# A change to a kernel

A Trainium2 kernel in raw Bass. Each change is traced through the code before it is run; then its result is given, and at the end why.

## The inputs

The reference program's inputs, by name, type and shape:

~~~text
x: float32 [6250, 128]
src: int32 [100000]
dst: int32 [100000]
edge_attr_128: float32 [100000, 128]
edge_type_8: int32 [100000]
L0_gnn_W: float32 [128, 128]
L0_gnn_b: float32 [128]
L0_gnn_We: float32 [128, 128]
L0_gnn_be: float32 [128]
L1_gnn_q_w: float32 [128, 128]
L1_gnn_q_b: float32 [128]
L1_gnn_k_w: float32 [128, 128]
L1_gnn_v_w: float32 [128, 128]
L1_gnn_out_w: float32 [128, 128]
L1_gnn_out_b: float32 [128]
L1_gnn_g1: float32 [128]
L1_gnn_b1: float32 [128]
L1_gnn_lin1_w: float32 [512, 128]
L1_gnn_lin1_b: float32 [512]
L1_gnn_lin2_w: float32 [128, 512]
L1_gnn_lin2_b: float32 [128]
L1_gnn_g2: float32 [128]
L1_gnn_b2: float32 [128]
L2_gnn_W1: float32 [8, 128, 256]
L2_gnn_root1: float32 [128, 256]
L2_gnn_b1: float32 [256]
L2_gnn_W2: float32 [8, 256, 128]
L2_gnn_root2: float32 [256, 128]
L2_gnn_b2: float32 [128]
L3_gnn_Wq: float32 [128, 128]
L3_gnn_bq: float32 [128]
L3_gnn_Wk: float32 [128, 128]
L3_gnn_bk: float32 [128]
L3_gnn_Wv: float32 [128, 128]
L3_gnn_bv: float32 [128]
L3_gnn_Wskip: float32 [128, 128]
L3_gnn_bskip: float32 [128]
L3_gnn_Wgate: float32 [256, 128]
L3_gnn_Wfuse: float32 [128, 128]
~~~

## The kernel

This version passes the check below. Parts that the changes do not touch are left out, as marked.

~~~python
from contextlib import ExitStack
import concourse.bass as bass
from concourse import mybir
P = 128
D = 128
N = 6250
E = 100000
NW = 50
NP = NW * P
REST = N - (N // P) * P
LASTW = N // P
T = 832
TB = 7
TA = TB * P
# ... lines 15 to 17 left out
S = 16
NS = T // S
# ... lines 20 to 30 left out
class Chain:
    def __init__(self, eng, sem):
        self.eng, self.sem, self.n = eng, sem, 0
    def step(self, ins):
        ins.then_inc(self.sem, 1)
        self.n = self.n + 1
        self.eng.wait_ge(self.sem, self.n)
class Semaphores:
    def __init__(self, nc):
        self.nc, self.out = nc, []
# ... lines 41 to 47 left out
            def _(pool):
                nc.clear_and_free_semaphores(out)
        self.out = []
def windows_of(nc, g, engine, first, count=4, at=TA, top=NW - 1):
    _, values = nc.values_load_multi_w_load_instructions(
        g.rows[0:1, bass.ds(first + at, count)], engines=(engine,), min_val=0, max_val=top,
        skip_runtime_bounds_check_because="tile_tables clamps every entry to this range")
    return values
def window_of(nc, g, engine, k):
    _, values = nc.values_load_multi_w_load_instructions(
        g.rows[0:1, bass.ds(k + 2 * TA, 1)], engines=(engine,), min_val=0, max_val=NW - 1,
        skip_runtime_bounds_check_because="the survey ranks the windows 0 to NW - 1")
    return values[0]
# ... lines 61 to 64 left out
class Stage:
    def __init__(self, nc, name):
        self.nc, self.name, self.ctx = nc, name, ExitStack()
    def __enter__(self):
        return self
    def __exit__(self, *a):
        self.ctx.close()
    def sb(self, name, shape, dt=F32):
        return self.ctx.enter_context(self.nc.sbuf_tensor(f"{self.name}_{name}", shape, dt))
    def ps(self, name, shape=(P, 512), dt=F32):
        return self.ctx.enter_context(self.nc.psum_tensor(f"{self.name}_{name}", list(shape), dt))
# ... lines 76 to 83 left out
        dsti, part = st.sb("dsti", [EP, EC], I32), st.sb("part", [EP, EC], I32)
# ... lines 85 to 87 left out
        first = st.sb("first", [P, NW + 1])
# ... lines 89 to 99 left out
        pf, ps = st.ps("pf"), st.ps("ps")
        x_rest, x_in, pairs_in, dst_in, src_in, copied, padf = (
            sem("sv_" + k) for k in ("x_rest", "x_in", "pairs_in", "dst_in", "src_in", "copied", "padf"))
        dv, fell, flagged, counted, counts_in, totalled = (
            sem("sv_" + k) for k in ("dv", "fell", "flagged", "counted", "counts_in", "totalled"))
# ... lines 105 to 145 left out
            def _(pe):
                pe.wait_ge(fell, 1)
                nc.tensor.matmul(pf[0:1, 0:1], falls[:, :], g.ones[0:CP, 0:1], start=True, stop=True).then_inc(flagged, 1)
                pe.wait_ge(counted, 1)
                nc.tensor.matmul(ps[:, 0:NW + 1], g.ones[0:EP, :], below[:, :],
                                 start=True, stop=True).then_inc(counts_in, 1)
# ... lines 152 to 240 left out
def tables(nc, g, sem, a, early, scratch):
    W = 16
    GR = EC // W
    B8 = TB + 1
    K = NW // 5
    EVEN, LAY = 24, 30
    with Stage(nc, "od") as od:
        si, part = od.sb("si", [EP, EC], I32), od.sb("part", [EP, EC], I32)
# ... lines 249 to 259 left out
        less, var, rstd, shift = (st.sb(k, [P, NW]) for k in ("less", "var", "rstd", "shift"))
# ... lines 261 to 263 left out
        ps = st.ps("ps")
        pt = [st.ps("pt0"), st.ps("pt1")]
# ... lines 266 to 463 left out
    S = 4
# ... lines 465 to 467 left out
        part = st.sb("part", [EP, EC], I32)
        digit, mask, run, pos, ones = (st.sb(k, [EP, EC]) for k in ("digit", "mask", "run", "pos", "ones"))
        posi = st.sb("posi", [EP, EC], I32)
        count, total, base = (st.sb(k, [EP, P]) for k in ("count", "total", "base"))
        before = st.sb("before", [EP, EP])
        pay_s, idx_s = st.sb("pay_s", [EP, S, 4], I32), st.sb("idx_s", [EP, S], I32)
        frow = st.sb("frow", [EP, S, D])
        ps, pb = st.ps("ps"), st.ps("pb")
        pld, numbered, counted, mm, placed, staged, passed, out = (
            sem("so" + k) for k in ("_pld", "_numbered", "_counted", "_mm", "_placed", "_staged", "_passed", "_out"))
        sent = [[sem(f"so_sent{k}{s}") for s in range(S)] for k in range(2)]
# ... lines 479 to 593 left out
class Nodes:
    def __init__(self, nc, g, sem, st, name, weights, biases, transposed, scale, queries):
        self.nc, self.g, self.queries, self.scale = nc, g, queries, scale
        self.weights, self.biases, self.transposed = weights, biases, transposed
        self.w, self.bias = st.sb("w", [P, 3 * D]), st.sb("bias", [P, 3 * D])
# ... lines 599 to 610 stand in the diff
    def x_of(self, v):
        return self.g.x[:, bass.ds(v * D, D)]
    def query_of(self, v):
        return self.queries[:, bass.ds(v * D, D)]
    def load(self, sp):
        for k in range(3):
            sp.dma_start(self.w[:, k * D:(k + 1) * D], self.weights[k]).then_inc(self.ld, 16)
            if self.biases[k] is not None:
                sp.dma_start(self.bias[:, k * D:(k + 1) * D], self.biases[k].partition_broadcast(P)).then_inc(self.ld, 16)
    def prepare(self, dve):
# ... lines 621 to 623 left out
        for k in range(3):
            if self.biases[k] is None:
                nc.vector.memset(self.bias[:, k * D:(k + 1) * D], 0.0)
        dve.wait_ge(self.ld, 16 * self.loads)
        c.step(nc.vector.tensor_scalar(self.w[:, 2 * D:], self.w[:, 2 * D:], self.scale, None, ALU.mult))
        nc.vector.tensor_scalar(self.bias[:, 2 * D:], self.bias[:, 2 * D:], self.scale, None,
# ... lines 630 to 637 stand in the diff
        sp.dma_start(self.g.stash_d[:, bass.ds(v * D + NP, D)], self.hc[:, :]).then_inc(self.h_kept, 16)
    def store(self, sp, k):
        v = self.window(mybir.EngineType.SP, k)
        sp.wait_ge(self.biased, k + 1)
        sp.dma_start(self.g.pair_d[bass.ds(v * P, P), :], self.vk[:, :]).then_inc(self.stored, 16)
    def land(self, sp):
        for one in (self.x_kept, self.h_kept, self.stored):
            sp.wait_ge(one, 16 * NW)
    def stats(self, act, k):
        nc = self.nc
        v = self.window(mybir.EngineType.Activation, k)
        act.nop(nofuse=True)
# ... lines 650 to 654 left out
        act.nop(nofuse=True)
# ... lines 656 to 658 left out
        nc.scalar.activation(self.rstd[:, :], self.var[:, :], ACT.Sqrt, bias=self.eps[:, :],
                             scale=1.0 / D).then_inc(self.rooted, 1)
    def scales(self, dve, k):
        nc = self.nc
        dve.wait_ge(self.rooted, k + 1)
# ... lines 664 to 674 stand in the diff
    def turn(self, pe, k):
        pe.wait_ge(self.normed, k + 1)
        self.nc.tensor.transpose(self.pt[:, 0:D], self.hc[:, :], self.g.ident[:, :]).then_inc(self.turned, 1)
    def move(self, act, k):
        act.wait_ge(self.turned, k + 1)
        self.nc.scalar.copy(self.ht[:, :], self.pt[:, 0:D]).then_inc(self.moved, 1)
    def project(self, pe, k, first=False):
        pe.wait_ge(self.moved, k + 1)
# ... lines 683 to 687 left out
    def add_bias(self, dve, k, first=False):
# ... lines 689 to 696 left out
def gather_nodes(nc, g, sem, name, table, index, coef, weights, biases, scale, queries):
    R = 32
    G = 4
    B = 6
    V = 4
    with Stage(nc, name) as st:
        rows = st.sb("rows", [P, R, D])
        sel = st.sb("sel", [P, V, G, P])
        ps = [st.ps(f"ps{b}") for b in range(B)]
        nodes = Nodes(nc, g, sem, st, name, weights, biases, False, scale, queries)
        gathered = [sem(f"{name}_g{r}") for r in range(R // G)]
        sel_made, summed, added = sem(name + "_sel"), sem(name + "_summed"), sem(name + "_added")
        with nc.Block() as block:
            @block.gpsimd
            def _(pool):
                for t in range(MOST):
                    n = t // G
                    if t >= R and t % G == 0:
                        pool.wait_ge(summed, t - R + G)
                    pool.indirect_dma_start(rows[:, t % R, :], None, table, bass.IndirectOffsetOnAxis(index[:, t:t + 1], 0)) \
                        .then_inc(gathered[n % (R // G)], 16)
# ... lines 718 to 730 stand in the diff
            def _(act):
                act.wait_ge(nodes.ready, 1)
                for k in range(NW):
                    act.wait_ge(added, min(S * (k + 3) + 12, T))
# ... lines 735 to 758 left out
            def _(dve):
# ... lines 760 to 780 left out
                for n in range(T // G):
                    i, q = n // (S // G), n % (S // G)
                    if n + 2 < T // G:
                        make_sel(n + 2)
                    for s in range(G):
# ... lines 786 to 796 stand in the diff
    B = 4
    H = 8
    N1 = T // R
    W0 = 2 * D + RELS
    WARM = 6
    acc, table = g.acc0, g.node_d
    DVE_, ACT_, SP_ = mybir.EngineType.DVE, mybir.EngineType.Activation, mybir.EngineType.SP
    with Stage(nc, "l0e") as st:
        rows = st.sb("rows", [P, R, 2 * D])
# ... lines 806 to 811 left out
        deg, both, part, more, has = (st.sb("deg", [P, 1]), st.sb("both", [P, 2]), st.sb("part", [P, 2]), st.sb("more", [P, 1]),
                                      st.sb("has", [P, 1]))
# ... lines 814 to 817 left out
        rstd, shift = st.sb("rstd", [P, 1]), st.sb("shift", [P, 1])
        junk, hc, ht = st.sb("junk", [P, D]), st.sb("hc", [P, D]), st.sb("ht", [P, D])
        vk, prod = st.sb("vk", [P, 2 * D]), st.sb("prod", [P, D])
        ps = [st.ps(f"ps{b}") for b in range(B)]
# ... lines 822 to 836 left out
        def cols(v, n=D):
            return bass.ds(v * n, n)
        with nc.Block() as block:
            @block.gpsimd
            def _(pool):
                for t in range(T):
                    if t >= R and t % G == 0:
                        pool.wait_ge(summed, t - R + G)
                    pool.indirect_dma_start(rows[:, t % R, 0:D], None, table,
                                            bass.IndirectOffsetOnAxis(g.src_i[:, t:t + 1], 0)).then_inc(gathered[t % R], 16)
            @block.sync
            def _(sp):
                def keep_x(k):
                    if here(k):
                        v = window_of(nc, g, SP_, k)
                        sp.wait_ge(x_done, k + 1)
                        sp.dma_start(g.stash_d[:, cols(v)], g.x[:, cols(v)]).then_inc(x_kept, 16)
# ... lines 854 to 858 left out
                def store(k):
                    if here(k):
                        v = window_of(nc, g, SP_, k)
                        sp.wait_ge(halved, k + 1)
                        sp.dma_start(g.pair_d[bass.ds(v * P, P), :], vk[:, :]).then_inc(stored, 16)
# ... lines 864 to 940 left out
                def move(k):
                    act.wait_ge(turned, k + 1)
                    reach(act, projected, k)
                    reach(act, ht_kept, 16 * k)
                    nc.scalar.copy(ht[:, :], ph[:, 0:D]).then_inc(moved, 1)
# ... lines 946 to 998 left out
                def turn(k):
                    pe.wait_ge(normed, k + 1)
                    reach(pe, moved, k)
                    nc.tensor.transpose(ph[:, 0:D], hc[:, :], g.ident[:, :]).then_inc(turned, 1)
# ... lines 1003 to 1037 left out
                def add(t, s, w):
                    dve.wait_ge(summed, t + 1)
                    reach(dve, added, t)
                    one = acc[:, bass.ds(w * W0, W0)]
                    nc.vector.tensor_tensor(one, one, ps[s][:, 0:W0], ALU.add).then_inc(added, 1)
# ... lines 1043 to 1148 left out
def after_first(nc, g, sem):
    W0 = 2 * D + RELS
    acc3 = g.acc0[:, :].rearrange("p (w f) -> p w f", f=W0)
    with Stage(nc, "l0b") as st:
        pc = st.ps("pc")
        dv, restored, lined = (sem("l0b_" + k) for k in ("dv", "restored", "lined"))
        with nc.Block() as block:
            @block.tensor
            def _(pe):
                pe.wait_ge(restored, 1)
                nc.tensor.matmul(pc[:, 0:NS], g.ones[0:1, :], g.dloc[0:1, 0:T:S], start=True, stop=True).then_inc(lined, 1)
            @block.vector
            def _(dve):
                c = Chain(dve, dv)
                late = slice((TB - 1) * P, TB * P)
                nc.vector.tensor_copy(g.dloc[:, late], g.late[:, 0, :]).then_inc(restored, 1)
                nc.vector.tensor_reduce(g.deg[:, :], acc3[:, :, 2 * D:], X, ALU.add)
                nc.vector.tensor_copy(g.src_i[:, late], g.late_src[:, :])
                c.step(nc.vector.tensor_copy(g.rel[:, late], g.late[:, 1, :]))
                nc.vector.tensor_copy(g.count[:, :].rearrange("p (w f) -> p w f", f=RELS), acc3[:, :, 2 * D:])
                nc.vector.scalar_tensor_tensor(g.msg_i[:, :], g.src_i[:, :], float(RELS), g.rel[:, :], ALU.mult, ALU.add)
# ... lines 1170 to 1176 stand in the diff
    R = 48
# ... lines 1178 to 1184 stand in the diff
        wide = st.sb("wide", [P, 2, S, P])
        sel = st.sb("sel", [P, V, G, P])
        ve = st.sb("ve", [P, V, G, aw])
# ... lines 1188 to 1191 left out
        both = st.sb("both", [P, 2 * P])
# ... lines 1193 to 1197 left out
        join = st.sb("join", [P, 2, P])
        top = st.sb("top", [P, P])
# ... lines 1200 to 1209 left out
        ps = [st.ps(f"ps{b}") for b in range(3)]
        px = pb[:, 2 * P:4 * P].rearrange("p (k s h) -> p k s h", k=2, h=HS)
# ... lines 1212 to 1223 left out
        with nc.Block() as block:
            @block.gpsimd
            def _(pool):
                for t in range(MOST):
# ... lines 1228 to 1230 left out
                    pool.indirect_dma_start(rows[:, t % R, :], None, g.pair_d,
# ... lines 1232 to 1237 stand in the diff
                        sp.wait_ge(selt_made, s - 1)
                    sp.dma_start(local[:, b, :], g.local_d[s * S * P:(s + 1) * S * P].partition_broadcast(P)) \
                        .then_inc(local_in[b], 16)
                    if s >= 2:
                        sp.wait_ge(fell, s - 1)
                        if first:
                            sp.wait_ge(firsts, s - 1)
                    sp.dma_start(mask[:, b, :, :].rearrange("p k e -> p (k e)"), g.mask_d[s * P:(s + 1) * P, :]) \
# ... lines 1246 to 1251 stand in the diff
                def look_up(n):
                    if n % GS == 0:
                        held["ws"] = windows_of(nc, g, mybir.EngineType.PE, n * G, S)
                    ws = held["ws"][n % GS * G:n % GS * G + G]
# ... lines 1256 to 1295 left out
                def sum_up(t):
# ... lines 1297 to 1301 left out
                    if t >= 6 and t % 2 == 0:
                        pe.wait_ge(added, t - 4)
# ... lines 1304 to 1309 stand in the diff
                    b = s - 1
                    here = 0 <= b < NS
                    if here:
# ... lines 1313 to 1318 stand in the diff
                    if here:
                        hand_back(b)
                    if s < NS:
# ... lines 1322 to 1324 left out
                        turn_weights(b)
# ... lines 1326 to 1331 stand in the diff
                    if s < NS:
                        turn_scores(s)
# ... lines 1334 to 1339 stand in the diff
                    act.wait_ge(selt_made, s + 1)
                    if s >= 2:
                        act.wait_ge(looked, GS * (s - 1))
                    nc.scalar.copy(wide[:, s % 2, :, :], selt[:, s % 2, :, :]).then_inc(widened, 1)
# ... lines 1344 to 1363 left out
                def put_beside(n):
# ... lines 1365 to 1369 left out
                    if first:
                        ins = nc.scalar.copy(ve[:, n % V, :, D:].rearrange("p i (k h) -> p i k h", k=2),
                                             weights[:, b % 2, :, k:k + G, :].rearrange("p k i h -> p i k h"))
                    else:
                        ins = nc.scalar.copy(ve[:, n % V, :, D:], weights[:, b % 2, 0, k:k + G, 0:heads])
                    ins.then_inc(beside, 1)
                act.wait_ge(set_up, 1)
# ... lines 1377 to 1388 stand in the diff
                def make_selt(s):
# ... lines 1390 to 1508 left out
                def add(t):
# ... lines 1510 to 1514 left out
                    if t % S == 0:
                        dve.wait_ge(scaled, 2 * (t // S) + 2)
                    if t >= 1:
                        dve.wait_ge(added, t)
                    part = acc[:, bass.ds(w * aw, aw)]
                    nc.vector.tensor_tensor(part, part, slot(t), ALU.add).then_inc(added, 1)
                nc.vector.memset(over[:, 0:1], FAR)
                nc.vector.memset(back[:, :], FAR)
                nc.vector.memset(scores[:, :, :], 0.0)
# ... lines 1524 to 1532 stand in the diff
                        scan_forward(b)
                    if has_z:
                        add(S * z + 8)
                    if has_b:
# ... lines 1537 to 1547 stand in the diff
                        add(S * z + 10)
                    if has_a:
# ... lines 1550 to 1555 stand in the diff
                    if has_a:
# ... lines 1557 to 1561 left out
                    if has_b:
# ... lines 1563 to 1568 stand in the diff
                    if has_a:
# ... lines 1570 to 1591 left out
                    if has_b:
                        add(S * b + 1)
                        weigh(GS * b + 2)
                        add(S * b + 2)
# ... lines 1596 to 1601 stand in the diff
    K = FF // P
    G = 4
    NG = -(-NW // G)
    PARTS = [0, 4, 16, 28, 40, NW]
# ... lines 1606 to 1610 left out
            acc = sacc.sb("acc", [P, NW * AW])
# ... lines 1612 to 1618 left out
                top, mx, den = (sd.sb(k, [P, NW, H]) for k in ("top", "mx", "den"))
# ... lines 1620 to 1643 left out
                def cols(k):
                    lo, hi = of_group(k)
                    return slice(lo * D, hi * D), (hi - lo) * D
# ... lines 1647 to 1724 left out
                        def mix(k):
                            pe.wait_ge(moved, k + 1)
                            if k >= 2:
                                pe.wait_ge(taken, k - 1)
                            nc.tensor.matmul(po[k % 2][:, 0:cols(k)[1]], ow[:, :], zt[:, k % 2, 0:cols(k)[1]],
                                             start=True, stop=True).then_inc(mixed, 1)
# ... lines 1731 to 1874 left out
def gather_relations(nc, g, sem, name, table, index, width, acc, a):
    R = 16
    G = 4
    B = 5
    LAG = 3
    K3 = 3 * RELS
    with Stage(nc, name) as st:
        rows = st.sb("rows", [P, R, width])
# ... lines 1883 to 1888 left out
        ps = [st.ps(f"ps{b}") for b in range(B)]
        pn = st.ps("pn")
        pt, pm = st.ps("pt"), st.ps("pm")
        pr = pt[:, HID:HID + D]
        w, root, bias = st.sb("w", [P, 2, RELS, D]), st.sb("root", [P, 2, D]), st.sb("bias", [P, D])
        hc, ht = st.sb("hc", [P, HID]), st.sb("ht", [P, 2, HID])
# ... lines 1895 to 1897 left out
        dv, split, selt_made, counted, marked, weighed, coef_made, sel_made, summed, added = (
            sem(f"{name}_{k}") for k in ("dv", "split", "selt", "counted", "marked", "weighed", "coef", "sel", "summed",
                                         "added"))
        ld, picked, turned, moved, rooted, mult, taken, biased, rtaken = (
            sem(f"{name}_{k}") for k in ("ld", "picked", "turned", "moved", "rooted", "mult", "taken", "biased", "rtaken"))
        stored = [sem(f"{name}_stored{b}") for b in range(2)]
        with nc.Block() as block:
            @block.gpsimd
            def _(pool):
                for t in range(MOST):
                    if t >= R and t % G == 0:
                        pool.wait_ge(summed, t - R + G)
                    pool.indirect_dma_start(rows[:, t % R, :], None, table,
                                            bass.IndirectOffsetOnAxis(index[:, t:t + 1], 0)).then_inc(gathered[t % R], 16)
            @block.sync
            def _(sp):
                def store(k):
                    v = window_of(nc, g, mybir.EngineType.SP, k)
                    sp.wait_ge(taken, 2 * k + 2)
                    sp.dma_start(g.msg2_d[bass.ds(v * P, P), :], msg[:, k % 2, :]).then_inc(stored[k % 2], 16)
# ... lines 1918 to 2040 left out
                def add(t, w):
                    dve.wait_ge(summed, t + 1)
                    if t >= 1:
                        dve.wait_ge(added, t)
                    part = acc[:, bass.ds(w * width, width)]
                    nc.vector.tensor_tensor(part, part, ps[t % B][:, 0:width], ALU.add).then_inc(added, 1)
# ... lines 2047 to 2099 left out
def layer2(nc, g, sem, a):
    with Stage(nc, "l2") as st:
        acc = st.sb("acc", [P, NW * HID])
        with Stage(nc, "l2a") as s1:
            W = 5
            K = NW // W
            x3 = g.x[:, :].rearrange("p (w f) -> p w f", f=D)
            w, root, bias = s1.sb("w", [P, RELS, HID]), s1.sb("root", [P, HID]), s1.sb("bias", [P, HID])
            ht = s1.sb("ht", [P, 2, D])
# ... lines 2109 to 2147 left out
                    def move(v):
                        act.wait_ge(turned, v + 1)
                        if v >= 2:
                            act.wait_ge(mult, 4 * (v - 1))
                        nc.scalar.copy(ht[:, v % 2, :], pt[v % 2][:, 0:D]).then_inc(moved, 1)
# ... lines 2153 to 2176 left out
                    def turn(v):
                        pe.wait_ge(normed, v + 1)
                        if v >= 2:
                            pe.wait_ge(moved, v - 1)
                        nc.tensor.transpose(pt[v % 2][:, 0:D], g.h[:, v * D:(v + 1) * D], g.ident[:, :]).then_inc(turned, 1)
# ... lines 2182 to 2235 left out
def layer3(nc, g, sem, a, out):
    H = 2
    AW = D + H
    with Stage(nc, "l3") as st:
        acc = st.sb("acc", [P, NW * AW])
        with Stage(nc, "l3t") as tables:
            queries = tables.sb("queries", [P, NP])
            gather_nodes(nc, g, sem, "l2f", g.msg2_d.rearrange("n (r f) -> (n r) f", r=RELS), g.msg_i, g.coef,
# ... lines 2244 to 2399 stand in the diff
    with ExitStack() as ctx:
        sem = Semaphores(nc)
        def sb(name, shape, dt=F32):
            return ctx.enter_context(nc.sbuf_tensor(name, shape, dt))
# ... lines 2404 to 2406 left out
        g.ident, g.ones = sb("ident", [P, P]), sb("ones", [P, P])
        g.xh = sb("xh", [P, 2 * NP])
# ... lines 2409 to 2415 left out
        g.rows = sb("rows", [1, 2 * TA + P], I32)
        g.deg = sb("deg", [P, NW])
        g.count = sb("count", [P, NW * RELS])
        g.rows_d = nc.dram_tensor("rows_d", (1, 2 * TA + P), I32, kind="Internal").ap()
        g.keys_d = nc.dram_tensor("keys_d", (P + T * P + P,), F32, kind="Internal").ap()
        g.node_d = nc.dram_tensor("node_d", (NP, D), F32, kind="Internal").ap()
        g.pair_d = nc.dram_tensor("pair_d", (NP, 2 * D), F32, kind="Internal").ap()
        g.stash_d = nc.dram_tensor("stash_d", (P, 2 * NP), F32, kind="Internal").ap()
# ... lines 2424 to 2439 left out
        first = middle.enter_context(Stage(nc, "l1t"))
        queries, own = first.sb("queries", [P, NP]), first.sb("own", [P, NW * 8])
# ... lines 2442 to 2474 left out
~~~

## The check

Each version is built for the chip and then run in the instruction-level simulator with its race detector on. The run must end, and the outputs must be finite and agree with the reference within bounds. A version can fail by a data race, a semaphore race, a deadlock, NaN or inf, wrong values, a read of memory that it has not written, or a refusal by the build. The simulator fills memory that was never written with NaN and refuses most reads of bytes that still belong to an earlier tile.

## Change 1, to the kernel above

~~~diff
--- before.py
+++ after.py
@@ -599,12 +599,12 @@
         self.total, self.less, self.var = st.sb("total", [P, 1]), st.sb("less", [P, 1]), st.sb("var", [P, 1])
         self.rstd, self.shift, self.eps = st.sb("rstd", [P, 1]), st.sb("shift", [P, 1]), st.sb("eps", [P, 1])
         self.junk, self.hc, self.ht = st.sb("junk", [P, D]), st.sb("hc", [P, D]), st.sb("ht", [P, D])
-        self.vk = st.sb("vk", [P, 2 * D])
+        self.vk, self.both = st.sb("vk", [P, 2 * D]), st.sb("both", [P, D])
         self.pt, self.po = st.ps("pt"), st.ps("po")
         (self.ld, self.ready, self.squared, self.rooted, self.scaled, self.normed, self.turned, self.moved, self.projected,
-         self.biased, self.queried, self.stored, self.h_kept, self.x_kept, self.dv) = (
+         self.biased, self.queried, self.stored, self.h_kept, self.x_kept, self.joined, self.dv) = (
             sem(f"{name}_{k}") for k in ("ld", "ready", "squared", "rooted", "scaled", "normed", "turned", "moved",
-                                         "projected", "biased", "queried", "stored", "h_kept", "x_kept", "ndv"))
+                                         "projected", "biased", "queried", "stored", "h_kept", "x_kept", "joined", "ndv"))
         self.loads = 3 + sum(b is not None for b in biases)
     def window(self, engine, k):
         return window_of(self.nc, self.g, engine, k)
@@ -630,8 +630,8 @@
                                 ALU.mult).then_inc(self.ready, 1)
     def keep_x(self, sp, k):
         v = self.window(mybir.EngineType.SP, k)
-        sp.wait_ge(self.rooted, k + 1)
-        sp.dma_start(self.g.stash_d[:, bass.ds(v * D, D)], self.x_of(v)).then_inc(self.x_kept, 16)
+        sp.wait_ge(self.joined, k + 1)
+        sp.dma_start(self.g.stash_d[:, bass.ds(v * D, D)], self.both[:, :]).then_inc(self.x_kept, 16)
     def keep_h(self, sp, k):
         v = self.window(mybir.EngineType.SP, k)
         sp.wait_ge(self.normed, k + 1)
@@ -664,11 +664,18 @@
         nc.vector.reciprocal(self.rstd[:, :], self.rstd[:, :]).then_inc(self.scaled, 1)
         dve.wait_ge(self.scaled, 2 * k + 1)
         nc.vector.tensor_tensor(self.shift[:, :], self.less[:, :], self.rstd[:, :], ALU.mult).then_inc(self.scaled, 1)
+    def join(self, dve, k, first=False):
+        v = self.window(mybir.EngineType.DVE, k)
+        dve.wait_ge(self.normed, k + 1)
+        if not first:
+            dve.wait_ge(self.x_kept, 16 * k)
+        self.nc.vector.tensor_tensor(self.both[:, :], self.x_of(v), self.hc[:, :], ALU.add).then_inc(self.joined, 1)
     def norm(self, act, k, first=False):
         v = self.window(mybir.EngineType.Activation, k)
         act.wait_ge(self.scaled, 2 * k + 2)
         if not first:
             act.wait_ge(self.h_kept, 16 * k)
+            act.wait_ge(self.joined, k)
         act.nop(nofuse=True)
         self.nc.scalar.activation(self.hc[:, :], self.x_of(v), ACT.Relu, bias=self.shift[:, :],
                                   scale=self.rstd[:, :]).then_inc(self.normed, 1)
@@ -718,13 +725,11 @@
             @block.sync
             def _(sp):
                 nodes.load(sp)
-                nodes.keep_x(sp, 0)
                 for k in range(NW):
                     nodes.keep_h(sp, k)
+                    nodes.keep_x(sp, k)
                     if k >= 1:
                         nodes.store(sp, k - 1)
-                    if k + 1 < NW:
-                        nodes.keep_x(sp, k + 1)
                 nodes.store(sp, NW - 1)
                 nodes.land(sp)
             @block.scalar
@@ -786,11 +791,14 @@
                         add(n * G + s)
                     if q == 1 and i >= 4:
                         nodes.scales(dve, i - 4)
+                    if q == 2 and i >= 4:
+                        nodes.join(dve, i - 4, first=i == 4)
                     if q == 3 and i >= 4:
                         nodes.add_bias(dve, i - 4, first=i == 4)
                 for k in range(NS - 4, NW):
                     nodes.scales(dve, k)
-                    nodes.add_bias(dve, k, first=False)
+                    nodes.join(dve, k)
+                    nodes.add_bias(dve, k)
 def gather_first(nc, g, sem, a, queries, own):
     R = 16
     G = 4
@@ -1170,7 +1178,135 @@
                 dve.wait_ge(lined, 1)
                 nc.vector.tensor_scalar(g.lead[:, :], pc[:, 0:NS], g.tile_f[:, 0:1], None, ALU.is_equal)
                 nc.vector.tensor_scalar(g.rest[:, :], pc[:, 0:NS], g.tile_f[:, 0:1], None, ALU.not_equal)
-def attention_edges(nc, g, sem, name, heads, queries, first, acc, aw):
+class Outputs:
+    H = 2
+    AW = D + H
+    EACH = NW + 2
+    def __init__(self, nc, g, sem, st, a, out, acc):
+        self.nc, self.g, self.a, self.out, self.acc = nc, g, a, out, acc
+        self.wskip, self.wg, self.wf = st.sb("wskip", [P, D]), st.sb("wg", [P, D]), st.sb("wf", [P, 2, D])
+        self.bs, self.den = st.sb("bs", [P, 1]), st.sb("den", [P, self.H])
+        self.both, self.h = st.sb("o_both", [P, 2, D]), st.sb("o_h", [P, 2, D])
+        self.z, self.ht, self.xt = st.sb("o_z", [P, D]), st.sb("o_ht", [P, D]), st.sb("o_xt", [P, D])
+        self.gates, self.diff = st.sb("o_gates", [P, 2, D]), st.sb("o_diff", [P, 2, D])
+        self.res = st.sb("o_res", [P, 2, D])
+        self.po = st.ps("o_po")
+        (self.ld, self.halved, self.clamped, self.capped, self.shared, self.evened, self.turned, self.moved, self.mixed,
+         self.biased, self.gated, self.acted, self.apart, self.weighed, self.done, self.sent) = (
+            sem(f"l3o_{k}") for k in ("ld", "halved", "clamped", "capped", "shared", "evened", "turned", "moved", "mixed",
+                                      "biased", "gated", "acted", "apart", "weighed", "done", "sent"))
+        self.landed = [sem(f"l3o_landed{b}") for b in range(2)]
+    def window(self, engine, k):
+        return window_of(self.nc, self.g, engine, k) if k < NW else LASTW - 1 + k - NW
+    def cols(self, v, at=0):
+        return bass.ds(v * D + at, D) if not isinstance(v, int) else slice(v * D + at, v * D + at + D)
+    def load(self, sp):
+        a, sent = self.a, self.ld
+        sp.dma_start(self.wskip[:, :], a["L3_gnn_Wskip"]).then_inc(sent, 16)
+        sp.dma_start(self.wg[:, :], a["L3_gnn_Wgate"][0:P, :]).then_inc(sent, 16)
+        sp.dma_start(self.wf[:, 0, :], a["L3_gnn_Wgate"][P:2 * P, :]).then_inc(sent, 16)
+        sp.dma_start(self.wf[:, 1, :], a["L3_gnn_Wfuse"]).then_inc(sent, 16)
+        sp.dma_start(self.bs[:, :], a["L3_gnn_bskip"].rearrange("(p o) -> p o", o=1)).then_inc(sent, 16)
+    def fetch(self, sp, k):
+        v = self.window(mybir.EngineType.SP, k)
+        if k >= 2:
+            sp.wait_ge(self.done, k - 1)
+        sp.dma_start(self.h[:, k % 2, :], self.g.stash_d[:, self.cols(v, NP)]).then_inc(self.landed[k % 2], 16)
+        sp.dma_start(self.both[:, k % 2, :], self.g.stash_d[:, self.cols(v)]).then_inc(self.landed[k % 2], 16)
+    def store(self, sp, k):
+        if k == 0:
+            sp.wait_ge(self.clamped, 1)
+        if k < NW:
+            v = windows_of(self.nc, self.g, mybir.EngineType.SP, k + P // 2, count=1, at=2 * TA, top=LASTW - 1)[0]
+            sp.wait_ge(self.done, k + 1)
+            sp.dma_start(self.out[bass.ds(v * P, P), :], self.res[:, k % 2, :]).then_inc(self.sent, 16)
+            return
+        if k == NW:
+            sp.wait_ge(self.sent, 16 * NW)
+        v = LASTW - 1 + k - NW
+        rows = min(P, N - v * P)
+        sp.wait_ge(self.done, k + 1)
+        sp.dma_start(self.out[v * P:v * P + rows, :], self.res[0:rows, k % 2, :]).then_inc(self.sent, 16)
+    def land(self, sp):
+        sp.wait_ge(self.sent, 16 * self.EACH)
+    def share(self, act, k):
+        nc = self.nc
+        v = self.window(mybir.EngineType.Activation, k)
+        act.wait_ge(self.shared, k + 1)
+        if k >= 1:
+            act.wait_ge(self.mixed, k)
+        for h in range(self.H):
+            at = h * (D // self.H)
+            act.nop(nofuse=True)
+            ins = nc.scalar.activation(self.z[:, at:at + D // self.H], self.acc[:, self.part(v, at, D // self.H)],
+                                       ACT.Copy, scale=self.den[:, h:h + 1])
+        ins.then_inc(self.evened, 1)
+    def part(self, v, at, n):
+        return bass.ds(v * self.AW + at, n) if not isinstance(v, int) else slice(v * self.AW + at, v * self.AW + at + n)
+    def move(self, act, k):
+        act.wait_ge(self.turned, k + 1)
+        if k >= 1:
+            act.wait_ge(self.gated, k)
+        self.nc.scalar.copy(self.ht[:, :], self.po[:, 0:D]).then_inc(self.moved, 1)
+    def shift(self, act, k):
+        act.wait_ge(self.mixed, k + 1)
+        self.nc.scalar.activation(self.xt[:, :], self.po[:, 0:D], ACT.Identity, bias=self.bs[:, 0:1]).then_inc(self.biased, 1)
+    def squash(self, act, k):
+        act.wait_ge(self.gated, k + 1)
+        if k >= 1:
+            act.wait_ge(self.weighed, k)
+        self.nc.scalar.activation(self.gates[:, :, :].rearrange("p k f -> p (k f)"), self.po[:, 0:2 * D],
+                                  ACT.Tanh).then_inc(self.acted, 1)
+    def turn(self, pe, k):
+        pe.wait_ge(self.landed[k % 2], 32 * (k // 2 + 1))
+        if k >= 1:
+            pe.wait_ge(self.acted, k)
+        self.nc.tensor.transpose(self.po[:, 0:D], self.h[:, k % 2, :], self.g.ident[:, :]).then_inc(self.turned, 1)
+    def mix(self, pe, k):
+        pe.wait_ge(self.moved, k + 1)
+        pe.wait_ge(self.evened, k + 1)
+        self.nc.tensor.matmul(self.po[:, 0:D], self.wskip[:, :], self.ht[:, :], start=True, stop=False)
+        self.nc.tensor.matmul(self.po[:, 0:D], self.z[:, :], self.g.ident[:, :], start=False, stop=True).then_inc(self.mixed, 1)
+    def gate(self, pe, k):
+        pe.wait_ge(self.biased, k + 1)
+        self.nc.tensor.matmul(self.po[:, 0:2 * D], self.xt[:, :], self.wf[:, :, :].rearrange("p k f -> p (k f)"),
+                              start=True, stop=False)
+        self.nc.tensor.matmul(self.po[:, 0:D], self.ht[:, :], self.wg[:, :], start=False, stop=True).then_inc(self.gated, 1)
+    def prepare(self, dve):
+        nc, g = self.nc, self.g
+        at = 2 * TA
+        nc.vector.tensor_scalar(g.rows[0:1, at + P // 2:at + P // 2 + NW], g.rows[0:1, at:at + NW], LASTW - 1, None,
+                                ALU.min).then_inc(self.clamped, 1)
+        dve.wait_ge(self.ld, 80)
+        nc.vector.tensor_scalar(self.wg[:, :], self.wg[:, :], 0.5, None, ALU.mult).then_inc(self.halved, 1)
+        nc.vector.tensor_scalar(self.wf[:, 0, :], self.wf[:, 0, :], 0.5, None, ALU.mult).then_inc(self.halved, 1)
+    def cap(self, dve, k):
+        v = self.window(mybir.EngineType.DVE, k)
+        if k >= 1:
+            dve.wait_ge(self.evened, k)
+        self.nc.vector.tensor_scalar(self.den[:, :], self.acc[:, self.part(v, D, self.H)], 0.5, None,
+                                     ALU.max).then_inc(self.capped, 1)
+    def invert(self, dve, k):
+        dve.wait_ge(self.capped, k + 1)
+        self.nc.vector.reciprocal(self.den[:, :], self.den[:, :]).then_inc(self.shared, 1)
+    def take_apart(self, dve, k):
+        dve.wait_ge(self.acted, k + 1)
+        self.nc.vector.tensor_tensor(self.diff[:, 0, :], self.gates[:, 1, :], self.h[:, k % 2, :],
+                                     ALU.subtract).then_inc(self.apart, 1)
+    def weigh(self, dve, k):
+        dve.wait_ge(self.apart, k + 1)
+        if k >= 1:
+            dve.wait_ge(self.done, k)
+        self.nc.vector.scalar_tensor_tensor(self.diff[:, 1, :], self.gates[:, 0, :], 1.0, self.diff[:, 0, :],
+                                            ALU.add, ALU.mult).then_inc(self.weighed, 1)
+    def finish(self, dve, k):
+        dve.wait_ge(self.weighed, k + 1)
+        dve.wait_ge(self.landed[k % 2], 32 * (k // 2 + 1))
+        if k >= 2:
+            dve.wait_ge(self.sent, 16 * (k - 1))
+        self.nc.vector.scalar_tensor_tensor(self.res[:, k % 2, :], self.diff[:, 1, :], 0.5, self.both[:, k % 2, :],
+                                            ALU.mult, ALU.add).then_inc(self.done, 1)
+def attention_edges(nc, g, sem, name, heads, queries, first, acc, aw, outputs=None):
     HD = D // heads
     G = 4
     GS = S // G
@@ -1178,7 +1314,10 @@
     RG = R // G
     V = 4
     own = 2 * heads if first else heads
+    late = outputs is not None
+    LAG = 5
     with Stage(nc, name) as st:
+        o = outputs(st) if late else None
         rows = g.xh[:, 0:R * 2 * D].rearrange("p (r f) -> p r f", f=2 * D)
         local = st.sb("local", [P, 2, S * P], BF16)
         selt = st.sb("selt", [P, 2, S, P], BF16)
@@ -1232,6 +1371,10 @@
                                             bass.IndirectOffsetOnAxis(g.src_i[:, t:t + 1], 0)).then_inc(gathered[n % RG], 16)
             @block.sync
             def _(sp):
+                if late:
+                    o.load(sp)
+                    o.fetch(sp, 0)
+                    o.fetch(sp, 1)
                 for s in range(NS):
                     b = s % 2
                     if s >= 2:
@@ -1246,6 +1389,15 @@
                         .then_inc(mask_in[b], 16)
                     sp.dma_start(ends[:, b, :, :], view(g.ends_d.tensor, s * S, [[0, HS], [TA, 2], [1, S]])) \
                         .then_inc(mask_in[b], 16)
+                    if late and s >= LAG + 2:
+                        o.store(sp, s - LAG - 2)
+                        o.fetch(sp, s - LAG)
+                if late:
+                    for k in range(NS - LAG - 2, o.EACH):
+                        o.store(sp, k)
+                        if k + 2 < o.EACH:
+                            o.fetch(sp, k + 2)
+                    o.land(sp)
             @block.tensor
             def _(pe):
                 held = {}
@@ -1304,6 +1456,8 @@
                     nc.tensor.matmul(slot(t), sel[:, n % V, t % G, :], ve[:, n % V, t % G, :],
                                      start=True, stop=True).then_inc(summed, 1)
                 pe.wait_ge(set_up, 1)
+                if late:
+                    pe.wait_ge(o.halved, 2)
                 look_up(0)
                 look_up(1)
                 for s in range(NS + 2):
@@ -1313,6 +1467,8 @@
                         summarise(b)
                     if s < NS:
                         look_up(GS * s + 2)
+                    if late and s >= LAG:
+                        o.turn(pe, s - LAG)
                     if b >= 1:
                         sum_up(S * (b - 1) + 14)
                         sum_up(S * (b - 1) + 15)
@@ -1326,6 +1482,8 @@
                     if s < NS - 1:
                         look_up(GS * s + 4)
                         look_up(GS * s + 5)
+                    if late and s >= LAG:
+                        o.mix(pe, s - LAG)
                     if here:
                         for k in range(4):
                             sum_up(S * b + k)
@@ -1334,6 +1492,13 @@
                     if here:
                         for k in range(4, 14):
                             sum_up(S * b + k)
+                    if late and s >= LAG:
+                        o.gate(pe, s - LAG)
+                if late:
+                    for k in range(NS + 2 - LAG, o.EACH):
+                        o.turn(pe, k)
+                        o.mix(pe, k)
+                        o.gate(pe, k)
             @block.scalar
             def _(act):
                 def widen(s):
@@ -1377,12 +1542,27 @@
                 widen(0)
                 widen(1)
                 for b in range(NS):
+                    k = b + 1 - LAG
+                    if late and k >= 1:
+                        o.squash(act, k - 1)
                     if b + 2 < NS:
                         widen(b + 2)
+                    if late and k >= 0:
+                        o.share(act, k)
+                        o.move(act, k)
                     exps(b)
                     take_weights(b)
                     for j in range(GS):
                         put_beside(GS * b + j)
+                    if late and k >= 0:
+                        o.shift(act, k)
+                if late:
+                    o.squash(act, NS - LAG)
+                    for k in range(NS + 1 - LAG, o.EACH):
+                        o.share(act, k)
+                        o.move(act, k)
+                        o.shift(act, k)
+                        o.squash(act, k)
             @block.vector
             def _(dve):
                 windows = {}
@@ -1524,9 +1704,14 @@
                 nc.vector.memset(diag[:, :], 0.0)
                 nc.vector.memset(acc[:, :], 0.0).then_inc(set_up, 1)
                 make_selt(0)
+                if late:
+                    o.prepare(dve)
                 for s in range(NS + 2):
                     b, z = s - 1, s - 2
                     has_a, has_b, has_z = s < NS, 0 <= b < NS, z >= 0
+                    if late and s >= LAG:
+                        dve.wait_ge(added, S * (s - 2) + 8)
+                        o.cap(dve, s - LAG)
                     if has_a:
                         product(GS * s)
                     if has_b:
@@ -1537,11 +1722,15 @@
                         scan_back(b)
                     if has_z:
                         add(S * z + 9)
+                    if late and s >= LAG:
+                        o.invert(dve, s - LAG)
                     if has_a:
                         reduce(GS * s)
                     if has_b:
                         spread_ends(b)
                         make_sel(GS * b)
+                    if late and s >= LAG + 1:
+                        o.take_apart(dve, s - LAG - 1)
                     if s + 1 < NS:
                         make_selt(s + 1)
                     if has_z:
@@ -1550,6 +1739,8 @@
                         product(GS * s + 1)
                     if has_z:
                         add(S * z + 11)
+                    if late and s >= LAG + 1:
+                        o.weigh(dve, s - LAG - 1)
                     if has_b:
                         scan_carries(b)
                         make_sel(GS * b + 1)
@@ -1563,6 +1754,8 @@
                         pick(b)
                     if has_z:
                         add(S * z + 13)
+                    if late and s >= LAG + 1:
+                        o.finish(dve, s - LAG - 1)
                     if has_b:
                         pick_sum(b)
                         make_sel(GS * b + 2)
@@ -1596,6 +1789,15 @@
                         weigh(GS * b + 3)
                         for k in range(3, 8):
                             add(S * b + k)
+                if late:
+                    dve.wait_ge(added, T)
+                    for k in range(NS + 1 - LAG, o.EACH):
+                        if k >= NS + 2 - LAG:
+                            o.cap(dve, k)
+                            o.invert(dve, k)
+                        o.take_apart(dve, k)
+                        o.weigh(dve, k)
+                        o.finish(dve, k)
 def layer1(nc, g, sem, a, queries, own):
     H = 8
     AW = D + 2 * H
@@ -2244,156 +2446,8 @@
                          [a["L3_gnn_Wv"], a["L3_gnn_Wk"], a["L3_gnn_Wq"]],
                          [a["L3_gnn_bv"], a["L3_gnn_bk"], a["L3_gnn_bq"]], 64.0 ** -0.5, queries)
             sem.give_back()
-            attention_edges(nc, g, sem, "l3te", H, queries, False, acc, AW)
-        acc3 = acc[:, :].rearrange("p (w f) -> p w f", f=AW)
-        with Stage(nc, "l3o") as so:
-            W = 10
-            K = NW // W
-            den = so.sb("den", [P, NW, H])
-            wskip, wg, wf = so.sb("wskip", [P, D]), so.sb("wg", [P, D]), so.sb("wf", [P, 2, D])
-            bs = so.sb("bs", [P, 1])
-            ht, xt = so.sb("ht", [P, 4, D]), so.sb("xt", [P, 3, D])
-            gates = so.sb("gates", [P, 3, 2, D])
-            diff = so.sb("diff", [P, 3, 2, D])
-            pt = [so.ps(f"pt{b}") for b in range(2)]
-            px = [so.ps(f"px{b}") for b in range(3)]
-            pg = [so.ps(f"pg{b}") for b in range(3)]
-            ld, dv, halved, scaled, turned, moved, mixed, biased, gated, acted, apart, weighed, joined, summed, sent = (
-                sem("l3o_" + k) for k in ("ld", "dv", "halved", "scaled", "turned", "moved", "mixed", "biased", "gated",
-                                          "acted", "apart", "weighed", "joined", "summed", "sent"))
-            h_in = [sem(f"l3o_h_in{k}") for k in range(K)]
-            x_in = [sem(f"l3o_x_in{k}") for k in range(K)]
-            with nc.Block() as block:
-                @block.sync
-                def _(sp):
-                    def fetch(k, start, landed):
-                        cols = slice(start + k * W * D, start + (k + 1) * W * D)
-                        sp.dma_start(g.xh[:, cols], g.stash_d[:, cols]).then_inc(landed, 16)
-                    fetch(0, NP, h_in[0])
-                    sp.dma_start(wskip[:, :], a["L3_gnn_Wskip"]).then_inc(ld, 16)
-                    sp.dma_start(wg[:, :], a["L3_gnn_Wgate"][0:P, :]).then_inc(ld, 16)
-                    sp.dma_start(wf[:, 0, :], a["L3_gnn_Wgate"][P:2 * P, :]).then_inc(ld, 16)
-                    sp.dma_start(wf[:, 1, :], a["L3_gnn_Wfuse"]).then_inc(ld, 16)
-                    sp.dma_start(bs[:, :], a["L3_gnn_bskip"].rearrange("(p o) -> p o", o=1)).then_inc(ld, 16)
-                    fetch(0, 0, x_in[0])
-                    for k in range(1, K):
-                        fetch(k, NP, h_in[k])
-                        fetch(k, 0, x_in[k])
-                    for k in range(K):
-                        v0, v1 = k * W, min((k + 1) * W, LASTW)
-                        sp.wait_ge(summed, (k + 1) * W)
-                        sp.dma_start(out[v0 * P:v1 * P, :].rearrange("(w p) f -> p w f", p=P),
-                                     g.x[:, v0 * D:v1 * D].rearrange("p (w f) -> p w f", f=D)).then_inc(sent, 16)
-                    sp.dma_start(out[LASTW * P:N, :], g.x[0:REST, LASTW * D:(LASTW + 1) * D]).then_inc(sent, 16)
-                    sp.wait_ge(sent, 16 * (K + 1))
-                @block.gpsimd
-                def _(pool):
-                    for k in range(K):
-                        cols = slice(k * W * D, (k + 1) * W * D)
-                        pool.wait_ge(h_in[k], 16)
-                        pool.wait_ge(x_in[k], 16)
-                        nc.gpsimd.tensor_tensor(g.x[:, cols], g.x[:, cols], g.h[:, cols], ALU.add).then_inc(joined, 1)
-                @block.scalar
-                def _(act):
-                    def move(v):
-                        act.wait_ge(turned, v + 1)
-                        if v >= 4:
-                            act.wait_ge(gated, v - 3)
-                        nc.scalar.copy(ht[:, v % 4, :], pt[v % 2][:, 0:D]).then_inc(moved, 1)
-                    def shift(v):
-                        act.wait_ge(mixed, v + 1)
-                        if v >= 3:
-                            act.wait_ge(gated, v - 2)
-                        nc.scalar.activation(xt[:, v % 3, :], px[v % 3][:, 0:D], ACT.Identity,
-                                             bias=bs[:, 0:1]).then_inc(biased, 1)
-                    def squash(v):
-                        act.wait_ge(gated, v + 1)
-                        if v >= 3:
-                            act.wait_ge(weighed, v - 2)
-                        nc.scalar.activation(gates[:, v % 3, :, :].rearrange("p k f -> p (k f)"), pg[v % 3][:, 0:2 * D],
-                                             ACT.Tanh).then_inc(acted, 1)
-                    act.wait_ge(ld, 80)
-                    move(0)
-                    move(1)
-                    shift(0)
-                    for v in range(NW):
-                        if v + 2 < NW:
-                            move(v + 2)
-                        if v + 1 < NW:
-                            shift(v + 1)
-                        squash(v)
-                @block.tensor
-                def _(pe):
-                    def turn(v):
-                        if v % W == 0:
-                            pe.wait_ge(h_in[v // W], 16)
-                        if v >= 2:
-                            pe.wait_ge(moved, v - 1)
-                        nc.tensor.transpose(pt[v % 2][:, 0:D], g.h[:, v * D:(v + 1) * D], g.ident[:, :]).then_inc(turned, 1)
-                    def mix(v):
-                        pe.wait_ge(moved, v + 1)
-                        if v % W == 0:
-                            pe.wait_ge(scaled, v // W + 1)
-                        if v >= 3:
-                            pe.wait_ge(biased, v - 2)
-                        nc.tensor.matmul(px[v % 3][:, 0:D], wskip[:, :], ht[:, v % 4, :], start=True, stop=False)
-                        nc.tensor.matmul(px[v % 3][:, 0:D], acc3[:, v, 0:D], g.ident[:, :],
-                                         start=False, stop=True).then_inc(mixed, 1)
-                    def gate(v):
-                        pe.wait_ge(biased, v + 1)
-                        if v >= 3:
-                            pe.wait_ge(acted, v - 2)
-                        nc.tensor.matmul(pg[v % 3][:, 0:2 * D], xt[:, v % 3, :], wf[:, :, :].rearrange("p k f -> p (k f)"),
-                                         start=True, stop=False)
-                        nc.tensor.matmul(pg[v % 3][:, 0:D], ht[:, v % 4, :], wg[:, :], start=False, stop=True) \
-                            .then_inc(gated, 1)
-                    pe.wait_ge(halved, 1)
-                    turn(0)
-                    turn(1)
-                    mix(0)
-                    for v in range(NW):
-                        if v + 2 < NW:
-                            turn(v + 2)
-                        if v + 1 < NW:
-                            mix(v + 1)
-                        gate(v)
-                @block.vector
-                def _(dve):
-                    c = Chain(dve, dv)
-                    c.step(nc.vector.tensor_scalar(den[:, :, :], acc3[:, :, D:], 0.5, None, ALU.max))
-                    c.step(nc.vector.reciprocal(den[:, :, :], den[:, :, :]))
-                    for k in range(K):
-                        ws = slice(k * W, (k + 1) * W)
-                        zk = acc3[:, ws, 0:D].rearrange("p w (h d) -> p w h d", h=H)
-                        nc.vector.tensor_tensor(zk, zk, den[:, ws, :].unsqueeze(3).broadcast_to([P, W, H, 64]),
-                                                ALU.mult).then_inc(scaled, 1)
-                        if k == 0:
-                            dve.wait_ge(ld, 80)
-                            nc.vector.tensor_scalar(wg[:, :], wg[:, :], 0.5, None, ALU.mult)
-                            c.step(nc.vector.tensor_scalar(wf[:, 0, :], wf[:, 0, :], 0.5, None, ALU.mult))
-                            nc.vector.engine_nop().then_inc(halved, 1)
-                    def part(v):
-                        dve.wait_ge(acted, v + 1)
-                        if v >= 3:
-                            dve.wait_ge(summed, v - 2)
-                        nc.vector.tensor_tensor(diff[:, v % 3, 0, :], gates[:, v % 3, 1, :], g.h[:, v * D:(v + 1) * D],
-                                                ALU.subtract).then_inc(apart, 1)
-                    def weigh(v):
-                        dve.wait_ge(apart, v + 1)
-                        nc.vector.scalar_tensor_tensor(diff[:, v % 3, 1, :], gates[:, v % 3, 0, :], 1.0, diff[:, v % 3, 0, :],
-                                                       ALU.add, ALU.mult).then_inc(weighed, 1)
-                    def add(v):
-                        xv = g.x[:, v * D:(v + 1) * D]
-                        if v % W == 0:
-                            dve.wait_ge(joined, v // W + 1)
-                        dve.wait_ge(weighed, v + 1)
-                        nc.vector.scalar_tensor_tensor(xv, diff[:, v % 3, 1, :], 0.5, xv, ALU.mult, ALU.add).then_inc(summed, 1)
-                    part(0)
-                    for v in range(NW):
-                        weigh(v)
-                        if v + 1 < NW:
-                            part(v + 1)
-                        add(v)
+            attention_edges(nc, g, sem, "l3te", H, queries, False, acc, AW,
+                            lambda st: Outputs(nc, g, sem, st, a, out, acc))
 class Held:
     pass
 def gnn_stack(nc, a, out):
~~~

### Trace

1. Hunks in order.
- Nodes gains `both` [P, D] and semaphore `joined`. `keep_x` stores `both` to `stash_d`; new `join` on VectorE adds x and `hc`; `norm` also waits `joined`.
- gather_nodes: SP order becomes keep_h(k), keep_x(k), store(k-1). VectorE runs join at q == 2 and in the tail.
- Class `Outputs`: SBUF buffers, one PSUM tile `po`, two `landed` semaphores, one `sent`, and stage semaphores.
- attention_edges: `o` on SP, PE, ACT and DVE, with LAG = 5 and tails.
- layer3: the old l3o stage is removed and `Outputs` passed in.

2. Nodes `both`. Writer: join(k), after `normed >= k + 1`, and for k > 0 after `x_kept >= 16 * k`. Reader: keep_x(k) after `joined >= k + 1`. Only one x_kept DMA is outstanding at a time, because join(k) waits for all k earlier stores before it allows store k. The count is unambiguous. `hc` has two readers beside PE: keep_h, covered by `h_kept >= 16 * k`, and join, covered by `joined >= k`. Closed.

3. Can SP and VectorE lock there? join(0) is at i = 4, q = 2, after scales(0) at q = 1. ACT norm(0) needs scaled 2, then join gets normed 1. join(1) needs keep_x(0), which SP reaches after keep_h(0). store(0) comes after keep_x(1), and add_bias(1) follows join(1) on VectorE. Tail: NS = 52, so k = 48 and 49, each scales, join, add_bias. No cycle. Whether another left-out user of Nodes calls keep_x cannot be seen.

4. Stash meaning. Formerly l3o added x and h on GpSimd and finished with `0.5 * diff + x`. Now the stash holds x + h, and `finish` adds `both`. h comes from `cols(v, NP)`, matching keep_h's `v * D + NP`. Values agree.

5. `po`, one bank: turn(k) waits acted k; move reads; mix waits moved k+1; shift reads; gate waits biased k+1; squash reads and increments acted. Every PE write follows the previous ACT read. mix and gate both begin with start=True; gate's second matmul adds onto columns 0:128, which its first has written. Sound by the Trainium skill's PSUM page on accumulation. The number of banks already used is in left-out lines.

6. Single buffers. `ht`: move(k) waits gated k. `xt`: shift(k) follows move(k) on ACT, same wait. `z`: share(k) waits mixed k. `den`: cap(k) waits evened k. `gates`: squash(k) waits weighed k. `diff[:,0]`: take_apart(k) needs acted k+1, which implies weighed k. `diff[:,1]`: weigh(k) waits done k. Closed. Weights: PE waits halved 2, behind ld 80 (five DMAs of 16).

7. `h` and `both` pairs: fetch(k) increments `landed[k % 2]` twice, total 32 per use; readers wait `32 * (k // 2 + 1)`. Fetch k+2 waits done k+1, after all readers of k. The two parities have separate semaphores, so no partial count can be mistaken. Closed.

8. Schedule. At DVE s = 5: cap(0) waits added 56; adds through 16*3+7 = 55 were issued, giving 56. invert(0) feeds ACT b = 4 share(0); PE s = 5 turns 0, mixes, gates. At s = 6 take_apart(0) needs squash(0), at ACT b = 5 after gate(0). PE's sum_up(16*4+12) in s = 5 needs added 72, reached at the end of DVE s = 5. Middle s = 20: SP stores 13 and fetches 15; finish(13) was in DVE s = 19. Last: DVE in-loop caps end at 48, take_apart at 47; the tail starts at 48 and caps from 49. ACT squash(47), then 48 to 51; PE tail 49 to 51; SP stores 45 to 51, fetches 47 to 51. All counts reach 52. No deadlock is shown. Whether window k is complete at added 16(k+3)+8 rests on the survey, left out.

9. Row clamp: `rows[at+64 : at+114]` lies within 2*TA+128, away from the ranks at at+0..49. SP waits clamped 1. k = 50, 51 give windows 47, 48 with 128 and 106 rows; the wait for sent 800 precedes them. Final values would be right.

10. `res` has two slots but one semaphore: `sp.wait_ge(self.done, k + 1)`, then a store with `.then_inc(self.sent, 16)`; finish has `if k >= 2: dve.wait_ge(self.sent, 16 * (k - 1))`. finish(1) has no sent wait, so done 2 lets store 1 issue; of `o`'s calls, between them SP only runs fetch(2), which waits done 1, never sent. finish(2) then waits sent 16 and overwrites `res[:, 0]`, which store 0 reads. Sixteen can be made of, say, 10 increments from store 0 and 6 from store 1.

11. Is that order saved by the shared SP queue? The Trainium skill's DMA page says completion is not FIFO per issuing engine, and that two DMAs in flight sharing a semaphore can meet such a wait early; it asks for one semaphore per in-flight slot. Middle: finish(20) waits sent 304 for stores 0 to 18, while store 19 is released by done 20 and only store 17 is known complete. The same ambiguity repeats. Nothing printed closes it.

12. Also, the clamped stores of windows 47, 48 and 49 all write DRAM rows of window 47. If two ranks are adjacent, stores k and k+1 may overlap unordered: a possible write-write race, dependent on the ranks.

13. Ranking: the `sent` wait exists from finish(2), independent of data, so it comes before the DRAM overlap, which depends on ranks and falls wherever they place it. PSUM and SBUF room cannot be summed. The forecast is a semaphore race on `l3o_sent`, with some chance that the simulator accepts it.

Verdict before the run: it fails with a semaphore race (chance of passing: 24 in 100).

### Result

The version passed the check.

## Why change 1 passed

A near version deadlocked:

~~~text
DeadlockException: Deadlock detected!
simulate(): machine quiescent with 5 timeline(s) still parked — deadlock:
  Core 0: DVE waits for SP, SP waits for DVE.
  The program has branches, so an instruction said to be still to come may never run.
  Core 0: DVE is stuck at I-110217 (EventSemaphore, just before kernel.py:1573): l3te_local1 (Sem131) is 48 and must be >= 64. SP I-93250 (DMACopy, kernel.py:1385) would add 16, but comes 7 instructions after I-129757, where SP is stuck; 22 more instructions would add to it.
[cut]
~~~

From that version to this one:

~~~diff
--- before.py
+++ after.py
@@ -1378,7 +1378,4 @@
                 for s in range(NS):
                     b = s % 2
-                    if late and s >= LAG + 2:
-                        o.store(sp, s - LAG - 2)
-                        o.fetch(sp, s - LAG)
                     if s >= 2:
                         sp.wait_ge(selt_made, s - 1)
@@ -1393,4 +1390,7 @@
                     sp.dma_start(ends[:, b, :, :], view(g.ends_d.tensor, s * S, [[0, HS], [TA, 2], [1, S]])) \
                         .then_inc(mask_in[b], 16)
+                    if late and s >= LAG + 2:
+                        o.store(sp, s - LAG - 2)
+                        o.fetch(sp, s - LAG)
                 if late:
                     for k in range(NS - LAG - 2, o.EACH):
~~~

The tightest place is SP's order inside one trip. `make_selt(s + 1)` in VectorE's trip s needs the `local` load of s + 1, and stands ahead of `o.finish(dve, s - LAG - 1)` in that trip. So `done` 1 (finish(0), trip 6) comes after make_selt(7).

In the near version, SP trip 7 began with `o.store(sp, s - LAG - 2)`, store(0), which waits `self.done` 1; the load of local 7 came after it. VectorE needed that load to reach finish(0). The message fits: `l3te_local1` is 48, the loads of trips 1, 3 and 5, and the fourth must bring it to 64; SP waits for DVE. It does not print which semaphore SP is stuck on; `done` is likely.

Here `o.store` and `o.fetch` follow the `local`, mask and ends loads. SP trip s then waits for `done` s - 6, produced in VectorE trip s - 1, whose make_selt(s) already has its load.

The reuse of `res` is also covered. fetch(k) is queued on SP after store(k - 2), and finish(k) waits `self.landed[k % 2]` in full. By the Trainium skill's DMA page, each engine's increment lands after that engine's earlier writes; both transfers have 128 partitions, hence 16 engines. That reading on a chip is not run.

The trace in hindsight. Steps 10 and 11 went wrong. Step 10 noted that "between them SP only runs fetch(2), which waits done 1, never sent", and assumed that fetch(2) ordered nothing. Yet finish(2) waits `self.landed[k % 2], 32 * (k // 2 + 1)`, 64, and fetch(2) stands behind store(0) on the same 16 engines. The strongly ordered increment, on the very page cited for non-FIFO completion, puts store(0) first. Step 11's "only store 17 is known complete" at finish(20) is false too: fetch(20) follows store(18), so the full `landed` count covers it. How the simulator judged the `sent` wait is not printed.

Step 8 reached "No deadlock is shown" without setting SP's local load against `make_selt(s + 1)`; the answer held, but the tightest place was not visited.

Step 12's overlap of clamped stores stands in the passing version. The run reported nothing; the ranks are not printed. The row store of window 47 at k = 50 follows `sent` 16 * NW, so final values do not depend on it.

To carry over. When stores that wait on a consumer join a queue that also feeds that consumer, check that each load needed before the awaited increment is issued ahead of the store. Before calling a shared DMA semaphore ambiguous, check whether another full-count wait, on a later DMA of the same queue using the same 16 engines, already covers the earlier transfer.
